# A change to a kernel

A Trainium2 kernel in Tile. Each change is traced through the code before it is run; then its result is given, and at the end why.

## The inputs

From the reference program:

~~~python
kernel_name = 'mk_conv_attn_hybrid_d2_conv_nchw128_a59702'
def setup_inputs(seed: int = 0):
    np.random.seed(seed)
    _w = jnp.asarray
    def _rec_inputs():
        import jax
        import jax.numpy as jnp
        _gk = jax.random.key(seed)
        x = -0.0006537 + 1.001 * jax.random.normal(jax.random.fold_in(_gk, 1), (8, 128, 48, 48), jnp.float32)
        return x
    x = _rec_inputs()
    def _L0_conv_setup():
        import jax, jax.numpy as jnp
        import numpy as np
        EMB = 16
        def _pos_table(side_len, d=EMB):
            pe = np.array([[p / np.power(10000.0, 2 * (j // 2) / d) for j in range(d)] if p != 0 else np.zeros(d) for p in range(side_len)])
            pe[1:, 0::2] = np.sin(pe[1:, 0::2])
            pe[1:, 1::2] = np.cos(pe[1:, 1::2])
            return jnp.asarray(pe, dtype=jnp.float32)
        def _pos_embeddings(side_len, d=EMB):
            t = _pos_table(side_len, d).reshape(d, side_len)
            px = jnp.broadcast_to(t[:, :, None], (d, side_len, side_len))
            py = jnp.broadcast_to(t[:, None, :], (d, side_len, side_len))
            return jnp.concatenate([px, py], axis=0)
        key = jax.random.key(seed)
        ks = jax.random.split(key, 7)
        B, C, S = (8, 128, 48)
        K = V = 128
        Cin = C + 2 * EMB
        sc = 0.02
        return {'x': jax.random.normal(ks[0], (B, C, S, S), dtype=jnp.float32), 'Wq': jax.random.normal(ks[1], (K, Cin), dtype=jnp.float32) * sc, 'bq': jax.random.normal(ks[2], (K,), dtype=jnp.float32) * sc, 'Wk': jax.random.normal(ks[3], (K, Cin), dtype=jnp.float32) * sc, 'bk': jax.random.normal(ks[4], (K,), dtype=jnp.float32) * sc, 'Wv': jax.random.normal(ks[5], (V, Cin), dtype=jnp.float32) * sc, 'bv': jax.random.normal(ks[6], (V,), dtype=jnp.float32) * sc}
    _L0_conv_all = _L0_conv_setup()
    _L0_conv_in = {k: v for k, v in _L0_conv_all.items() if k in ('Wq', 'bq', 'Wk', 'bk', 'Wv', 'bv', )}
    del _L0_conv_all
    def _L1_attn_setup():
        import jax, jax.numpy as jnp
        import numpy as np
        TEMPERATURE = 1.0
        key = jax.random.key(seed)
        x = jax.random.normal(key, (4, 4096, 128), dtype=jnp.float32)
        return {'x': x}
    _L1_attn_all = _L1_attn_setup()
    _L1_attn_in = {k: v for k, v in _L1_attn_all.items() if k in ()}
    del _L1_attn_all
    def _L1_ffn_setup():
        import jax, jax.numpy as jnp
        import numpy as np
        BN_EPS = 1e-05
        key = jax.random.key(seed)
        k1, k2, k3 = jax.random.split(key, 3)
        B, T, I, H = (64, 2048, 128, 128)
        x = jax.random.normal(k1, (B, T, I), dtype=jnp.float32)
        W = jax.random.normal(k2, (H, I), dtype=jnp.float32) * (1.0 / np.sqrt(I))
        V = jnp.linalg.qr(jax.random.normal(k3, (H, H), dtype=jnp.float32))[0]
        gamma = jnp.ones((H,), dtype=jnp.float32)
        beta = jnp.zeros((H,), dtype=jnp.float32)
        return {'x': x, 'W': W, 'V': V, 'gamma': gamma, 'beta': beta}
    _L1_ffn_all = _L1_ffn_setup()
    _L1_ffn_in = {k: v for k, v in _L1_ffn_all.items() if k in ('W', 'V', 'gamma', 'beta', )}
    del _L1_ffn_all
    return {
        "x": x,
        "L0_conv_Wq": _L0_conv_in["Wq"],
        "L0_conv_bq": _L0_conv_in["bq"],
        "L0_conv_Wk": _L0_conv_in["Wk"],
        "L0_conv_bk": _L0_conv_in["bk"],
        "L0_conv_Wv": _L0_conv_in["Wv"],
        "L0_conv_bv": _L0_conv_in["bv"],
        "L1_ffn_W": _L1_ffn_in["W"],
        "L1_ffn_V": _L1_ffn_in["V"],
        "L1_ffn_gamma": _L1_ffn_in["gamma"],
        "L1_ffn_beta": _L1_ffn_in["beta"],
    }
~~~

## The kernel

This version passes the check below. Parts that the changes do not touch are left out, as marked.

~~~python
import math
from collections import deque
from contextlib import ExitStack
from functools import partial
import numpy as np
import concourse.bass as bass
import concourse.tile as tile
from concourse import mybir
from concourse.bass import ds, ts
from concourse.masks import make_identity
from concourse._compat import with_exitstack
F32 = mybir.dt.float32
# ... lines 13 to 16 left out
DRAM = bass.MemoryType.DRAM
EMB = 16
NPE = 2 * EMB
GROUPS = 32
MASKED = -10000.0
SEGS = 96
SEG_GROUPS = 3
# ... lines 24 to 37 left out
    py = np.broadcast_to(t[:, None, :], (EMB, side, side))
    ones = np.ones((1, side, side), np.float32)
    return np.ascontiguousarray(np.concatenate([px, py, ones], axis=0).reshape(NPE + 1, side * side))
def position_parts(side):
    rows = position_rows(side)
    parts = np.zeros((NPE + 1, 2, side), np.float32)
# ... lines 44 to 47 left out
def general_path(ctx: ExitStack, tc: tile.TileContext, x, wq, bq, wk, bk, wv, bv, w_ffn, v_ffn, gamma, beta, pe, out):
    nc = tc.nc
    B, C, H, W = x.shape
    N = H * W
    P = 128
    assert C == P and N % P == 0
    NB = N // P
    CH = 512
    QC = 384
    NQ = N // QC
# ... lines 58 to 61 left out
    dpool = ctx.enter_context(tc.tile_pool(name="dram", bufs=1, space=DRAM))
    xs = cpool.tile([P, N, B], F32, tag="xs", name="xs")
    t2_d = dpool.tile([P, B, N], F32, tag="t2_d", name="t2_d")
# ... lines 65 to 83 left out
    with ExitStack() as actx:
        apool = actx.enter_context(tc.tile_pool(name="aconst", bufs=1))
# ... lines 86 to 90 left out
        work = actx.enter_context(tc.tile_pool(name="work", bufs=2))
        small = actx.enter_context(tc.tile_pool(name="small", bufs=3))
# ... lines 93 to 95 left out
        def psum_s(name):
            return ps_s.tile([P, CH], F32, tag="s", name=name)
# ... lines 98 to 134 left out
        wpT = apool.tile([NPE + 1, 3, P], F32, tag="wpT", name="wpT")
# ... lines 136 to 152 left out
        def pop(n=1):
            for _ in range(n):
                if pend:
                    pend.popleft()()
# ... lines 157 to 211 left out
        def causal_attention(b, q, k, vT):
# ... lines 213 to 215 left out
            done = [0]
# ... lines 217 to 246 left out
            def attend(i, ps, cs):
# ... lines 248 to 262 left out
                before = None
                for j in range(len(ch)):
# ... lines 265 to 268 left out
                    before = (j, pT)
# ... lines 270 to 277 left out
                on = work.tile([P, P], F32, tag="on", name=f"on_{b}_{i}")
# ... lines 279 to 290 left out
                    st = small.tile([P, 6], F32, tag="st", name=f"st_{b}_{i}")
# ... lines 292 to 305 left out
            before = None
            for i in range(NB):
# ... lines 308 to 313 left out
                before = (i, *exponentials(i, ss, nm))
# ... lines 315 to 319 left out
        def full_attention(b, xhT, xh, done):
            xt = xbuf[b]
            LAG = 2
            def tail(j, o, acc):
                c = {}
                cols = ts(j, QC)
                def residual():
# ... lines 327 to 331 left out
                    t2 = work.tile([P, QC], F32, tag="t2", name=f"t2_{b}_{j}")
# ... lines 333 to 338 left out
                        nc.tensor.transpose(tp[:, ts(g, P)], c["t2"][:, ts(g, P)], ident)
# ... lines 340 to 396 left out
        pop(len(pend))
    LS = N // SEGS
    TS = 8 * LS
    TZ = CH // B
    with ExitStack() as rctx:
        rc = rctx.enter_context(tc.tile_pool(name="rconst", bufs=1))
# ... lines 403 to 406 left out
        def load_t2(j):
            t2buf[j] = rp.tile([P, B, TS], F32, tag="t2r", name=f"t2r_{j}")
            nc.sync.dma_start(t2buf[j], t2_d[:, :, ts(j, TS)])
        load_t2(0)
        load_t2(1)
        mv = rc.tile([P, 2], F32, tag="bn_mv", name="bn_mv")
        nc.vector.bn_aggr(mv, stats)
        a = rc.tile([P, 1], F32, tag="bn_a", name="bn_a")
        rsqrt(rc, a, mv[:, 1:2], 1e-5, "bn")
        nc.vector.tensor_mul(a, a, gb[:, 0:1])
        c = rc.tile([P, 1], F32, tag="bn_c", name="bn_c")
        nc.vector.tensor_mul(c, mv[:, 0:1], a)
        nc.vector.tensor_sub(c, gb[:, 1:2], c)
        wa = rc.tile([P, P], F32, tag="wa", name="wa")
# ... lines 421 to 424 left out
        waT = rc.tile([P, P], F32, tag="waT", name="waT")
        nc.vector.tensor_copy(waT, pw[:, 0:P])
        crow = rc.tile([1, P], F32, tag="crow", name="crow")
        nc.vector.tensor_copy(crow, pw[0:1, P : 2 * P])
        orow = rc.tile([1, CH], F32, tag="orow", name="orow")
        nc.vector.memset(orow, 1.0)
        def inputs(j):
            z = ps_z.tile([P, TZ, B], F32, tag="z", name=f"z_{j}")
            nc.tensor.matmul(z, waT, xs[:, ts(j, TZ), :], start=True, stop=False)
            nc.tensor.matmul(z, crow, orow, start=False, stop=True)
            return z
        y0 = rc.tile([P, B], F32, tag="y0", name="y0")
# ... lines 437 to 439 left out
        for t in range(N):
            j, s = divmod(t, TZ)
            if s == 0:
                z = z_next
            if s == TZ // 2 and (j + 1) * TZ < N:
                z_next = inputs(j + 1)
            jj, ss = divmod(t, TS)
            if ss == 0:
                y = rp.tile([P, TS, B], F32, tag="y", name=f"y_{jj}")
                if (jj + 2) * TS < N:
# ... lines 450 to 453 left out
            if ss == TS - 1:
                o = rp.tile([P, LS, B, TS // LS], F32, tag="res", name=f"res_{jj}")
                nc.vector.tensor_add(
                    o, y.rearrange("p (s l) b -> p l b s", l=LS), t2buf.pop(jj).rearrange("p b (s l) -> p l b s", l=LS)
                )
                g, s0 = divmod(jj * TS // LS, SEGS // SEG_GROUPS)
                for l in range(LS):
                    nc.sync.dma_start(out[g, :, l, :, s0 : s0 + TS // LS], o[:, l])
class Chain:
    def __init__(self, steps, at):
        self.steps, self.at, self.done = deque(steps), at, 0
class Stream:
    HOP = 0.15
    def __init__(self):
        self.now, self.chains = 0.0, []
        self.free = {"DVE": 0.0, "ACT": 0.0, "POOL": 0.0}
    def spend(self, cost, ready=0.0):
        self.now = max(self.now, ready) + cost
        return self.now
    def then(self, at, ops):
        for engine, us in ops:
            if engine:
                at = max(at + self.HOP, self.free[engine]) + us
                self.free[engine] = at
            else:
                at += us
        return at + self.HOP
    def add(self, steps, after=0.0):
        chain = Chain(steps, self.now + after)
        self.chains.append(chain)
        return chain
    def run(self, chain):
        work, cost, ops = chain.steps.popleft()
        chain.done += 1
        if not chain.steps:
            self.chains.remove(chain)
        end = self.spend(cost, chain.at) if cost else max(self.now, chain.at)
        chain.at = self.then(end, ops)
        work()
    def tick(self):
        for _ in range(2):
            ready = [c for c in self.chains if c.at <= self.now]
            if not ready:
                return
            self.run(ready[0])
# ... lines 499 to 508 stand in the diff
        self.now = max(self.now, chain.at)
@with_exitstack
def fast_path(ctx: ExitStack, tc: tile.TileContext, x, pe, w_ffn, out, x_tok, w_qkv, w_pos, pe_rc, v_t, gamma_beta, flag):
    nc = tc.nc
    B, C, H, W = x.shape
    N = H * W
    P = 128
    assert C == P and N % P == 0
    NB = N // P
    CH = 512
    QC = 384
    NQ = N // QC
    QB = QC // P
    SCALE = 1.0 / math.sqrt(P)
    US = 4 / 2400.0
    x_v = x.rearrange("b c h w -> b c (h w)")
    cpool = ctx.enter_context(tc.tile_pool(name="const", bufs=1))
    dpool = ctx.enter_context(tc.tile_pool(name="dram", bufs=1, space=DRAM))
    LS = N // SEGS
    SG = SEGS // SEG_GROUPS
    SJ = QC // LS
    wx = cpool.tile([P, LS, B, SEGS], F32, tag="wx", name="wx")
# ... lines 531 to 536 stand in the diff
    ident = cpool.tile([P, P], F32, tag="ident", name="ident")
    make_identity(nc, ident)
    ones = cpool.tile([P, 1], F32, tag="ones", name="ones")
    nc.gpsimd.memset(ones, 1.0)
    mhalf = cpool.tile([P, QB], F32, tag="mhalf", name="mhalf")
    nc.gpsimd.memset(mhalf, -0.5)
    stats = cpool.tile([P, B * NQ, 6], F32, tag="stats", name="stats")
# ... lines 544 to 553 left out
    with ExitStack() as actx:
        apool = actx.enter_context(tc.tile_pool(name="aconst", bufs=1))
        big = actx.enter_context(tc.tile_pool(name="big", bufs=1))
        t1p = actx.enter_context(tc.tile_pool(name="t1p", bufs=NQ))
        pp = actx.enter_context(tc.tile_pool(name="pp", bufs=6))
        pbp = actx.enter_context(tc.tile_pool(name="pbp", bufs=2))
        tpool = actx.enter_context(tc.tile_pool(name="tpool", bufs=2))
        gpool = actx.enter_context(tc.tile_pool(name="gpool", bufs=3))
        qp = actx.enter_context(tc.tile_pool(name="qp", bufs=4))
        work = actx.enter_context(tc.tile_pool(name="work", bufs=2))
        work1 = actx.enter_context(tc.tile_pool(name="work1", bufs=1))
        small = actx.enter_context(tc.tile_pool(name="small", bufs=3))
        small2 = actx.enter_context(tc.tile_pool(name="small2", bufs=2))
# ... lines 567 to 569 left out
        def psum_s(name):
            return ps_s.tile([P, CH], F32, tag="s", name=name)
# ... lines 572 to 574 left out
        def chunk_tile(tag, name, holder=None, steps=0, bufs=2):
            if holder is not None:
                before = holders.setdefault(tag, deque([({}, 0)] * bufs))
                old, n = before.popleft()
                before.append((holder, steps))
                if "chain" in old:
                    st.advance(old["chain"], n)
            return (work if bufs == 2 else work1).tile([P, QC], F32, tag=tag, name=name)
# ... lines 583 to 585 left out
        def load_x(b, pieces=2):
            xbuf[b] = big.tile([P, N], F32, tag="x", name=f"x_{b}")
            for h in range(pieces):
                nc.sync.dma_start(xbuf[b][:, ts(h, N // pieces)], x_v[b, :, ts(h, N // pieces)])
# ... lines 590 to 601 left out
        nc.gpsimd.memset(triu, 1.0)
        nc.gpsimd.affine_select(
            out=triu, in_=triu, compare_op=ALU.is_ge, fill=0.0, base=0, pattern=[[1, P]], channel_multiplier=-1
        )
        shift = apool.tile([P, 1], F32, tag="shift", name="shift")
# ... lines 607 to 616 stand in the diff
        for h in range(2):
            nc.sync.dma_start(pe_sb[h][: NPE + 1, :], pe[:, ts(h, N // 2)])
        nc.sync.dma_start(w1, w_ffn)
        nc.sync.dma_start(vT_f, v_t)
        nc.sync.dma_start(gb, gamma_beta)
        def ffn_centred():
            s = small.tile([P, 1], F32, tag="gn_d", name="w_sum")
            nc.vector.tensor_reduce(s, w1, AX.X, ALU.add)
            nc.vector.tensor_scalar_mul(s, s, 1.0 / P)
            nc.vector.tensor_scalar(w1, w1, s, None, ALU.subtract)
        def ffn_turned():
# ... lines 628 to 630 left out
        same = apool.tile([P, R, SQ], F32, tag="same", name="same")
# ... lines 632 to 636 left out
        mine = apool.tile([P, NQ - 1, R, QB], F32, tag="mine", name="mine")
        nc.gpsimd.memset(mine, 1.0)
        nc.gpsimd.affine_select(
            out=mine, in_=mine, compare_op=ALU.is_ge, fill=0.0, base=0, pattern=[[0, NQ - 1], [-SQ, R], [0, QB]], channel_multiplier=1
        )
        nc.gpsimd.affine_select(
            out=mine, in_=mine, compare_op=ALU.is_ge, fill=0.0, base=SQ - 1, pattern=[[0, NQ - 1], [SQ, R], [0, QB]], channel_multiplier=-1
# ... lines 644 to 649 left out
        st = Stream()
        order = ExitStack()
        order.enter_context(tc.manual_schedule())
        EARLY = 3
        norm_of = {}
        def group_norm(b):
            xt = xbuf[b]
            c = {}
            def part1():
                gs = small2.tile([P, NQ, 6], F32, tag="gn_st", name=f"gn_st_{b}")
                for j in range(NQ):
# ... lines 661 to 664 left out
            def part2():
# ... lines 666 to 673 left out
                nc.vector.scalar_tensor_tensor(e, d, d, mv[:, 1:2], ALU.mult, ALU.add)
                c["mg"], c["e"] = mg, e
            def part3():
                tp = psum_t(f"gn_v_{b}")
                nc.tensor.matmul(tp[:, 0:1], grp, c["e"], start=True, stop=True)
                rs = small2.tile([P, 1], F32, tag="gn_rs", name=f"gn_rs_{b}")
# ... lines 680 to 687 stand in the diff
            ps = psum_s("pb_rc")
            for j in range(2):
                nc.tensor.matmul(
                    ps[:, ts(j, 2 * SIDE)], wpT[: NPE + 1, j, :], rc_sb[: NPE + 1, :], start=True, stop=True
                )
            nc.scalar.copy(rcs[:, 2 * SIDE : 6 * SIDE], ps[:, : 4 * SIDE])
# ... lines 694 to 700 stand in the diff
                k = QC // SIDE
                nc.gpsimd.tensor_add(
                    made[n][:, j, :].rearrange("p (i s) -> p i s", s=SIDE),
                    rc[:, j, ts(n, k)].unsqueeze(2).to_broadcast([P, k, SIDE]),
                    rc[:, j, SIDE:].unsqueeze(1).to_broadcast([P, k, SIDE]),
                )
            else:
                pe_c = pe_sb[n // (NQ // 2)][: NPE + 1, ts(n % (NQ // 2), QC)]
                ps = psum_s(f"pb_{n}_{j}")
                for m in range(0, QC, P):
                    nc.tensor.matmul(ps[:, ds(m, P)], pe_c[:, ds(m, P)], wpT[: NPE + 1, j, :], start=True, stop=True)
                nc.scalar.copy(made[n][:, j, :], ps[:, :QC])
            parts[n] += 1
            if parts[n] == 3:
# ... lines 715 to 735 stand in the diff
                    largest[b] = small2.tile([P, 2, NQ], F32, tag="largest", name=f"largest_{b}")
                mg, rs = norm_of[b]
                c["xn"] = chunk_tile("xn", f"xn_{b}_{n}", c, 4)
                nc.vector.tensor_scalar(c["xn"], xbuf[b][:, cols], mg, rs, ALU.subtract, ALU.mult)
            def part(j):
                def f():
                    xn = c["xn"]
                    ps = psum_s(f"pj_{b}_{n}_{j}")
# ... lines 744 to 748 left out
                    z = chunk_tile("z", f"z_{b}_{n}_{j}")
                    nc.vector.tensor_add(z, ps[:, :QC], c["pb"][:, j, :])
                    if j == 0:
                        queries[b, n] = qp.tile([P, QC], F32, tag="q", name=f"q_{b}_{n}")
                    dst = (queries[b, n], keys[b][:, cols], vals[b][:, cols])[j]
# ... lines 754 to 759 stand in the diff
                        if n == NQ - 1 and b + 1 < B:
                            st.add([(partial(load_x, b + 1), 0.0, [])], 5.0)
                return f
            def extremes():
                for i in range(2):
# ... lines 765 to 771 stand in the diff
            nc.vector.tensor_reduce(qk, largest[b], AX.X, ALU.max)
            nc.vector.tensor_mul(bound[:, b : b + 1], qk[:, 0:1], qk[:, 1:2])
        def moments(y, name, tag):
            mv = small.tile([P, QB, 2], F32, tag=f"mv_{tag}", name=f"mv_{name}")
            for g in range(QB):
# ... lines 777 to 794 left out
        def turned_back(src, name):
            tp = psum_t(name)
            out_ap = tp[:, :QC].rearrange("p (a g r) -> p g a r", a=R, g=QB)
            for g in range(QB):
                nc.tensor.transpose(out_ap[:, g], src[:, ts(g, P)], ident)
            return tp
        def turn_result(o, name, holder, blocks_first):
            ot = chunk_tile("o", f"ot_{name}", holder, 1)
# ... lines 803 to 809 left out
        def token_major(holder, ot, name, tag, steps):
            d = dpool.tile([P, QC], F32, tag=f"o_{tag}", name=f"o_d_{name}")
            def store():
                nc.sync.dma_start(d, ot)
            def load():
                holder["o"] = to = chunk_tile(tag, f"to_{name}", holder, steps, bufs=1)
# ... lines 816 to 818 left out
            return [(store, 0.0, [("", 5.0)]), (load, 0.0, [("", 5.0)])]
# ... lines 820 to 826 left out
        class Causal:
# ... lines 828 to 830 left out
            def items():
                chunks = []
                for j in range(NQ):
                    others, own = list(range(QB * j)), list(range(QB * j, QB * (j + 1)))
                    chunks.append(others[:QB] + own + others[QB:])
                return listed(chunks)
            @staticmethod
            def offset(j, m):
                return max(0, m - QB * j) * P
# ... lines 840 to 852 stand in the diff
                nc.tensor.matmul(s[:, off:QC], keys[b][:, ts(m, P)], queries[b, j][:, off:], start=True, stop=True)
                p = pp.tile([P, QC], F32, tag="p", name=f"p_{b}_{j}_{m}")
                nc.scalar.activation(p[:, off:], s[:, off:QC], AF.Exp, scale=SCALE)
                ops = [("ACT", 0.16 + (QC - off) * 0.00085)]
                if m >= QB * j:
                    nc.gpsimd.tensor_mul(p[:, off : off + P], p[:, off : off + P], triu)
                    ops.append(("POOL", 0.5))
                return p, st.then(st.spend((QC - off) * US), ops)
            def product(self, j, m, o, p, ready, first, last):
                b, off = self.b, self.offset(j, m)
                nc.tensor.matmul(o[:, off:QC], vals[b][:, ts(m, P)], p[:, off:], start=first, stop=last)
                st.spend((QC - off) * US, ready)
# ... lines 865 to 867 left out
                if self.sums[j][1] is None:
                    self.whose[j] = {}
                    a = chunk_tile("acc", f"acc_{b}_{j}", self.whose[j], 2 if CAUSAL_FAR and j < NQ - 1 else 1)
# ... lines 871 to 877 left out
                st.then(ready, [("DVE", 0.15 + (QC - off) * 0.00105)])
            def after(self, j, o):
                b = self.b
                cols = ts(j, QC)
                acc = self.sums.pop(j)[1]
                c = self.whose.pop(j)
                far = CAUSAL_FAR and j < NQ - 1
                if far:
                    ot = turn_result(o, f"c_{b}_{j}", c, False)
                    at = st.then(st.now, [("DVE", 0.57)])
                    through = token_major(c, ot, f"c_{b}_{j}", "toc", 5)
                else:
                    o_sb = chunk_tile("o", f"oc_{b}_{j}", c, 3)
                    nc.scalar.copy(by_block(o_sb), o[:, :QC].rearrange("p (a g r) -> p a g r", a=R, g=QB))
                    at = st.then(st.now, [("ACT", 0.5)])
# ... lines 893 to 895 left out
                def turn():
                    ta = chunk_tile("ta", f"ta_{b}_{j}", bufs=1)
                    nc.vector.transpose(ta, acc)
                    c["parts"] = small.tile([P, R * QB], F32, tag="parts", name=f"parts_{b}_{j}")
                    nc.vector.tensor_reduce(c["parts"], ta.rearrange("p (k c) -> p k c", c=SQ), AX.X, ALU.add)
                def sums():
                    tp = psum_t(f"dn_{b}_{j}")
                    k = R * QB
                    nc.tensor.matmul(tp[:, :k], same.rearrange("p a c -> p (a c)"), c["parts"], start=True, stop=True)
# ... lines 905 to 907 left out
                    nc.vector.tensor_reduce(ri, own.rearrange("p a g -> p g a"), AX.X, ALU.add)
                    nc.vector.reciprocal(ri, ri)
                    c["ri"] = ri
                def residual():
                    to = None if far else transposed(o_sb, f"oc_t_{b}_{j}")
                    for g in range(QB):
# ... lines 914 to 916 left out
                        nc.vector.scalar_tensor_tensor(
                            yg, block_of(c["o"], g) if far else to[:, ts(g, P)], c["ri"][:, g : g + 1], yg, ALU.mult, ALU.add
# ... lines 919 to 923 left out
                def normed():
                    if j == 0:
                        x_hat[b] = (
                            big.tile([P, NB, P], F32, tag="xhT", name=f"xhT_{b}"), big.tile([P, N], F32, tag="xh", name=f"xh_{b}")
# ... lines 928 to 930 left out
                def back():
                    tp = transposed(c["y"], f"tb_{b}_{j}")
                    nc.scalar.copy(x_hat[b][1][:, cols], tp[:, :QC])
                c["chain"] = normed_chunks[b, j] = st.add([
                    *through[:1],
                    (turn, 0.0, [("DVE", 1.05)]),
                    *through[1:],
                    (sums, 0.15, [("DVE", 0.55)]),
                    (residual, 0.0 if far else 0.35, [("DVE", 2.6)]),
                    (rooted, 0.0, [("POOL", 0.9)]),
                    (normed, 0.0, [("DVE", 1.1)]),
                    (back, 0.35, [("ACT", 0.5)]),
                ], max(at, st.free["DVE"]) + 0.2 - st.now)
        class Full:
            before = {}
            def __init__(self, b):
                self.b = b
                self.tsum, self.tiles, self.stored, self.loaded = {}, {}, {}, {}
                self.pairs = [(i, j) for j in range(NQ) for i in range(j)]
                self.used, self.to_store = 0, deque()
            @staticmethod
            def items():
                chunks = []
                for j in range(NQ):
                    behind = list(range(j + 1, NQ))
                    ahead = [("direct", QB * n + g) for n in ([0] + behind if j == 0 else behind + [j]) for g in range(QB)]
                    turn = [("turned", i, g) for i in range(j) for g in range(QB)]
# ... lines 958 to 971 left out
            def store(self):
                j, n, t, at = self.to_store.popleft()
                d = dpool.tile([P, R, QB * QB * SQ], F32, tag=f"e_{j}_{n}", name=f"e_{self.b}_{j}_{n}")
                nc.sync.dma_start(d, t.rearrange("p b j m r -> p b (j m r)"))
                self.stored[j, n] = d, max(at, st.now)
# ... lines 977 to 983 left out
            def turned(self, j, m, p, ready):
# ... lines 985 to 994 left out
                at = st.then(ready, [("DVE", 0.57)])
# ... lines 996 to 1004 left out
            def begin(self, j, what, first):
# ... lines 1006 to 1010 left out
                if first and b + 1 < B:
                    if j == 1:
                        norm_chain[b + 1] = st.add(group_norm(b + 1))
                    if j == NQ - 2:
                        st.finish(norm_chain[b + 1])
                        project(b + 1, 0)
                self.prefetch()
                if what[0] == "turned":
                    i, g = what[1:]
                    while (i, j) not in self.loaded:
                        while self.pairs[len(self.loaded)] not in self.stored:
                            self.store()
# ... lines 1023 to 1026 left out
                s = psum_s(f"s1_{b}_{j}_{m}")
# ... lines 1028 to 1030 left out
                return p, st.then(st.spend(QC * US), [("ACT", 0.58)])
            def product(self, j, what, o, p, ready, first, last):
# ... lines 1033 to 1039 left out
                else:
                    nc.tensor.matmul(o[:, :QC], xhT[:, what[1], :], p, start=first, stop=last)
                    st.then(ready, [("ACT", 0.2)])
                    if what[1] // QB > j:
                        self.turned(j, what[1], p, ready)
                st.spend(QC * US, ready)
            def after(self, j, o):
                b, rows, tsum = self.b, self.rows, self.tsum
                cols = ts(j, QC)
                c = {}
                last = b == B - 1 and j >= NQ - 2
                far = FULL_FAR and not (b == B - 1 and j >= NQ - 3)
                if far:
                    ot = turn_result(o, f"f_{b}_{j}", c, True)
                    at = st.then(st.now, [("DVE", 0.57)])
                    through = token_major(c, ot, f"f_{b}_{j}", "tof", 4)
                else:
                    o_sb = chunk_tile("o", f"of_{b}_{j}", c, 2)
                    nc.scalar.copy(o_sb, o[:, :QC])
                    at = st.then(st.now, [("ACT", 0.5)])
                    through = []
                F = len(through)
                def sums():
                    dn = small2.tile([P, QB], F32, tag="dn", name=f"dn_{b}_{j}")
                    nc.vector.tensor_reduce(dn, rows[:, QB * j : QB * (j + 1), : j + 1], AX.X, ALU.add)
                    n = NQ - 1 - j
                    if n:
# ... lines 1067 to 1072 left out
                        own = small2.tile([P, NQ - 1, R, QB], F32, tag="own", name=f"own_{b}_{j}")
# ... lines 1074 to 1077 left out
                        nc.vector.tensor_reduce(more, own[:, :n].rearrange("p n a g -> p g (n a)"), AX.X, ALU.add)
# ... lines 1079 to 1082 left out
                def residual():
                    tp = None if far else transposed(o_sb, f"of_t_{b}_{j}")
                    t2 = chunk_tile("t2", f"t2_{b}_{j}", c, 5 if last else 2 + F, bufs=1)
                    for g in range(QB):
                        aps = t2[:, ts(g, P)], t1_tok[b, j][:, ts(g, P)]
                        if far:
                            aps = [i.rearrange("p (k c) -> p k c", k=R) for i in aps]
                        nc.vector.scalar_tensor_tensor(
                            aps[0], block_of(c["o"], g) if far else tp[:, ts(g, P)], c["ri"][:, g : g + 1], aps[1], ALU.mult, ALU.add
                        )
                    c["t2"] = t2
                    c["mv"], c["ve"] = moments(t2, f"f{b}_{j}", "l2")
                    if not last:
                        c["tt"] = chunk_tile("turn", f"tt_{b}_{j}", c, 5 + F, bufs=1)
                        nc.vector.transpose(
                            c["tt"].rearrange("p (k g r) -> p g k r", k=R, g=QB), t2.rearrange("p (g k c) -> p g k c", g=QB, k=R)
                        )
                def rooted():
                    c["rs"] = roots[j % 2]
                    nc.gpsimd.tensor_tensor(c["rs"][:, :QB], c["ve"], mhalf, ALU.pow)
                    if b == B - 1 and j == NQ - 1:
                        idle(psum_s("idle_last"), 14)
                def turn_root():
                    nc.vector.transpose(roots_t[j % 2], c["rs"])
                def spread():
                    c["rs_d"] = dpool.tile([1, QC], F32, tag=f"rs_{j % 2}", name=f"rs_{b}_{j}")
# ... lines 1109 to 1111 left out
                    d = t2_d[:, b, cols].rearrange("(k c) (a f) -> a c k f", c=SQ, a=R)
                    for r in range(R):
                        nc.sync.dma_start(d[r], c["tt"][ts(r, SQ)].rearrange("c (k f) -> c k f", k=R))
                def fetch():
                    c["t2x"] = chunk_tile("t2x", f"t2x_{b}_{j}", c, 7 + F, bufs=1)
                    nc.sync.dma_start(c["t2x"], t2_d[:, b, cols])
# ... lines 1118 to 1126 stand in the diff
                    nc.vector.bn_stats(stats[:, b * NQ + j, :], c["scale"])
                def stored():
                    store()
                    nc.scalar.copy(wx[:, :, b, ts(j, SJ)], c["scale"].rearrange("p (s l) -> p l s", l=LS))
                def normed():
                    c["x2"] = chunk_tile("t2x", f"x2_{b}_{j}", c, 6, bufs=1)
# ... lines 1133 to 1145 stand in the diff
                    tp = turned_back(c["x2"], f"tx_{b}_{j}")
                    c["xc"] = chunk_tile("scale", f"xc_{b}_{j}", c, 7, bufs=1)
                    nc.scalar.copy(c["xc"], tp[:, :QC])
                def statistics():
                    tp = psum_t(f"wx_{b}_{j}")
                    nc.tensor.matmul(tp[:, :QC], w1T, c["xc"], start=True, stop=True)
                    if b == B - 1 and j == NQ - 1:
                        idle(psum_s("idle_last2"), 8)
# ... lines 1154 to 1165 stand in the diff
                    ]
                else:
                    steps = [
                        (turn_root, 0.0, [("DVE", 0.15)]),
                        (spread, 0.0, [("", 10.0)]),
                        (fetch, 0.0, [("", 9.0)]),
                        (product, QC * US, [("DVE", 1.0)]),
                        (stored, 0.0, [("ACT", 0.85)]),
                    ]
                c["chain"] = self.before["chain"] = st.add([
                    *through,
                    (sums, 0.15, [("DVE", 0.8)]),
                    (residual, 0.0 if far else 0.35, [("DVE", 3.2)]),
                    (rooted, 0.0, [("POOL", 0.9)]),
# ... lines 1180 to 1194 stand in the diff
        idle(psum_s("idle_m"), 4)
# ... lines 1196 to 1208 stand in the diff
            part, items = Causal(b), Causal.items()
            if b:
                for k in range(QB):
                    stream.insert(len(stream) - 2 * QB + k + 1, (part, *items[k]))
                items = items[QB:]
# ... lines 1214 to 1217 left out
        for n in range(len(stream) + LAG):
# ... lines 1219 to 1221 left out
            if n >= LAG:
# ... lines 1223 to 1225 left out
                part.product(j, what, o[part, j], *ready.pop(n - LAG), first, last)
                if last:
                    part.after(j, o.pop((part, j)))
# ... lines 1229 to 1233 left out
    G = SEG_GROUPS
    TZ = 2
    TO = [4] + [2] * (G - 1)
    assert LS * SEGS == N and WARM % TZ == 0 and LS % TO[0] == 0 and SG * B * TZ == CH
    with ExitStack() as rctx:
        rc = rctx.enter_context(tc.tile_pool(name="rconst", bufs=1))
        rst = [rctx.enter_context(tc.tile_pool(name=f"rst{g}", bufs=4 if g == 0 else 6)) for g in range(G)]
        rres = rctx.enter_context(tc.tile_pool(name="rres", bufs=6))
        rlast = rctx.enter_context(tc.tile_pool(name="rlast", bufs=4))
# ... lines 1243 to 1252 stand in the diff
        nc.gpsimd.memset(zero, 0.0)
        pw = ps_w.tile([P, CH], F32, tag="w", name="pw")
        zs = [deque() for _ in range(G)]
        banks = [deque() for _ in range(G)]
        for t in range(-WARM, -WARM + 2 * TZ, TZ):
            for g in range(G):
                z = ps_z[g].tile([P, TZ, B, SG], F32, tag="z", name=f"z_{g}_{t}")
                nc.tensor.matmul(z.rearrange("p t b s -> p (t b s)"), zero[:, :P], zero, start=True, stop=True)
                banks[g].append(z)
        idle(pw[:, 2 * P :], 8)
        mv = rc.tile([P, 2], F32, tag="bn_mv", name="bn_mv")
        nc.vector.bn_aggr(mv, stats)
        a = rc.tile([P, 1], F32, tag="bn_a", name="bn_a")
        rsqrt(rc, a, mv[:, 1:2], 1e-5, "bn")
        nc.vector.tensor_mul(a, a, gb[:, 0:1])
        c = rc.tile([P, 1], F32, tag="bn_c", name="bn_c")
        nc.vector.tensor_mul(c, mv[:, 0:1], a)
        nc.vector.tensor_sub(c, gb[:, 1:2], c)
        def inputs(g, t):
            z = banks[g].popleft() if banks[g] else ps_z[g].tile([P, TZ, B, SG], F32, tag="z", name=f"z_{g}_{t}")
            s0 = g * SG
            if t >= 0:
                nc.vector.tensor_scalar(z, wx[:, t : t + TZ, :, s0 : s0 + SG], a, c, ALU.mult, ALU.add)
            else:
                before = wx[:, LS + t : LS + t + TZ]
                if g:
                    nc.vector.tensor_scalar(z, before[:, :, :, s0 - 1 : s0 + SG - 1], a, c, ALU.mult, ALU.add)
                else:
                    nc.vector.tensor_scalar(z[:, :, :, 1:], before[:, :, :, : SG - 1], a, c, ALU.mult, ALU.add)
                    nc.vector.tensor_scalar(z[:, :, :, 0:1], before[:, :, :, 0:1], a, c, ALU.mult, ALU.add)
            return z
        prev, warm, y = [], [], [None] * G
        for g in range(G):
            y0 = rc.tile([P, B, SG], F32, tag=f"y0_{g}", name=f"y0_{g}")
            nc.gpsimd.memset(y0, 0.5)
            prev.append(y0)
            warm.append(rc.tile([P, B, SG], F32, tag=f"warm_{g}", name=f"warm_{g}"))
            zs[g].append(inputs(g, -WARM))
        d = rc.tile([P, G, B, SG], F32, tag="d", name="d")
        dm = rc.tile([P, G], F32, tag="dm", name="dm")
        def seams(g):
            n = SG if g < G - 1 else SG - 1
            nc.vector.tensor_sub(d[:, g, :, : SG - 1], prev[g][:, :, : SG - 1], warm[g][:, :, 1:])
            if n == SG:
                nc.vector.tensor_sub(d[:, g, :, SG - 1 :], prev[g][:, :, SG - 1 :], warm[g + 1][:, :, 0:1])
# ... lines 1298 to 1306 stand in the diff
        fl = rc.tile([1, 4], F32, tag="fl", name="fl")
        nc.vector.reduce_max(fl[:, 0:1], pw[0:1, :B], AX.X)
        nc.vector.tensor_scalar(fl[:, 1:2], fl[:, 0:1], LOGIT_BOUND / SCALE, None, ALU.is_gt)
        for t in range(-WARM, LS):
            s = t % TZ
            for g in range(G):
                if s == 0 and t + TZ < LS:
                    zs[g].append(inputs(g, t + TZ))
                so = t % TO[g]
                if so == 0:
                    y[g] = rst[g].tile([P, TO[g], B, SG], F32, tag="y", name=f"y_{g}_{t}")
# ... lines 1318 to 1321 left out
                prev[g] = to
                if t == -1 and g == 0:
                    nc.vector.memset(warm[0][:, :, 0:1], 0.0)
                if s == TZ - 1:
                    zs[g].popleft()
# ... lines 1327 to 1338 stand in the diff
        for k, (l0, g) in enumerate((l, g) for l in range(LM, LS, TZ) for g in range(G)):
            add_residual(g, l0, ys[g, l0])
            if k:
                continue
            nc.tensor.matmul(pw[0:1, P : P + 1], off, ones[:, 0:1], start=True, stop=True)
            nc.vector.tensor_scalar(flag, pw[0:1, P : P + 1], fl[:, 1:2], 0.5, ALU.add, ALU.is_gt)
# ... lines 1345 to 1358 left out
def kernel(**inputs):
# ... lines 1360 to 1363 left out
    for name in _INS:
        a = np.ascontiguousarray(inputs[name])
        arrays[f"in_{name}_dram"] = a
        args.append(nc.dram_tensor(f"in_{name}_dram", a.shape, mybir.dt.from_np(a.dtype), kind="ExternalInput").ap())
    shape = arrays["in_x_dram"].shape
    args.append(nc.inline_tensor(position_rows(shape[2]), name="position_rows").ap())
    B, C, H, W = shape
# ... lines 1371 to 1380 left out
    for name, a in more.items():
        arrays[f"in_{name}_dram"] = a = np.ascontiguousarray(a)
        laid.append(nc.dram_tensor(f"in_{name}_dram", a.shape, mybir.dt.from_np(a.dtype), kind="ExternalInput").ap())
    G, L = SEG_GROUPS, H * W // SEGS
    args.append(nc.dram_tensor("out_0_dram", (G, C, L, B, SEGS // G), F32, kind="ExternalOutput").ap())
# ... lines 1386 to 1389 left out
~~~

## The check

Each version is built for the chip and then run in the instruction-level simulator with its race detector on. The run must end, and the outputs must be finite and agree with the reference within bounds. A version can fail by a data race, a semaphore race, a deadlock, NaN or inf, wrong values, a read of memory that it has not written, or a refusal by the build. The simulator fills memory that was never written with NaN and refuses most reads of bytes that still belong to an earlier tile. Tile gives a tile its slot at its first write; tiles of one tag take their slots in the order in which the code first writes them, while other ready work may be reordered; a deadlock over slots is found when the kernel is built. The race detector takes semaphore waits and drains, with what follows from them, as order. Queue order serves between TensorE's matmuls and transposes, except in the row-tile case below; on another engine it does not order a compute instruction's write after an earlier compute instruction's read, whatever the distance. It also counts as data races, when nothing orders them, two engines on one PSUM bank and 32-partition quadrant, reads included; two matmuls from different row tiles of one tiling mode into one bank and quadrant; and two Pool instructions in which different Q7 cores both read or both write the same 16 partitions, the cores being counted from each operand's start partition. A wait on an engine's compute instruction covers its earlier compute instructions. Most reads of SBUF or PSUM bytes last written under another tensor's name are refused, padding included.

## Change 1, to the kernel above

~~~diff
--- before.py
+++ after.py
@@ -499,10 +499,6 @@
     def advance(self, chain, done):
         while chain.done < done:
             self.run(chain)
-    def reach(self, chain, done):
-        self.advance(chain, done)
-        if chain.done == done:
-            self.now = max(self.now, chain.at)
     def finish(self, chain):
         while chain.steps:
             self.run(chain)
@@ -531,6 +527,7 @@
     t2_d = dpool.tile([P, B, N], F32, tag="t2_d", name="t2_d")
     LM = LS - 4
     t2l_d = dpool.tile([P, LS - LM, B, SG], F32, tag="t2l_d", name="t2l_d")
+    t2s_d = dpool.tile([P, SEG_GROUPS - 1, B, LS, SG], F32, tag="t2s_d", name="t2s_d")
     posb_d = dpool.tile([P, NQ, 3, QC], F32, tag="posb_d", name="posb_d")
     SQ = 32
     R = P // SQ
@@ -607,10 +604,10 @@
         nc.gpsimd.memset(shift, LN_SHIFT)
         wT = apool.tile([P, 3, P], F32, tag="wT", name="wT")
         pe_sb = [gpool.tile([P, N // 2], F32, tag="g", name=f"pe_{h}") for h in range(2)]
-        wpT = tpool.tile([P, N // 2], F32, tag="t", name="wpT")[:, : 3 * P].rearrange("p (j c) -> p j c", j=3)
         SIDE = pe_rc.shape[-1]
         rcs = gpool.tile([P, N // 2], F32, tag="g", name="rcs")
         rc_sb = rcs[:, : 2 * SIDE]
+        wpT = rcs[:, 6 * SIDE : 6 * SIDE + 3 * P].rearrange("p (j c) -> p j c", j=3)
         nc.scalar.dma_start(wpT[: NPE + 1], w_pos)
         nc.scalar.dma_start(rc_sb[: NPE + 1, :], pe_rc.rearrange("k i s -> k (i s)"))
         nc.sync.dma_start(wT, w_qkv)
@@ -680,8 +677,8 @@
                 rsqrt(small2, rs, tp[:, 0:1], 1e-5, "gn")
                 norm_of[b] = c["mg"], rs
             return [(part1, 0.0, [("DVE", 3.6)]), (part2, 0.15, [("DVE", 0.6)]), (part3, 0.15, [("DVE", 0.15), ("POOL", 0.9)])]
-        keys, vals, queries, largest, projected = {}, {}, {}, {}, {}
-        pos, pos_loads, made, parts = {}, {}, {}, [0] * NQ
+        keys, vals, queries, largest, projected, ends = {}, {}, {}, {}, {}, {}
+        pos, pos_loads, made, making, parts = {}, {}, {}, {}, [0] * NQ
         rc = rcs[:, 2 * SIDE : 6 * SIDE].rearrange("p (j s) -> p j s", j=2)
         assert QC % SIDE == 0
         def position_sums():
@@ -694,7 +691,7 @@
         def positions(n, j):
             if n not in made:
                 if n < 2:
-                    pos[0, n] = made[n] = pbp.tile([P, 3, QC], F32, tag="pb", name=f"pb_0_{n}")
+                    made[n] = pbp.tile([P, 3, QC], F32, tag="pb", name=f"pb_0_{n}")
                 else:
                     made[n] = tpool.tile([P, 3 * QC], F32, tag="t", name=f"pb_0_{n}").rearrange("p (j c) -> p j c", j=3)
             if j < 2:
@@ -715,21 +712,22 @@
                 nc.sync.dma_start(posb_d[:, n], made[n])
         def load_positions(b, n):
             def f():
-                if b == 0:
-                    st.advance(making, 3 * (n - 1))
                 pos[b, n] = pbp.tile([P, 3, QC], F32, tag="pb", name=f"pb_{b}_{n}")
                 nc.sync.dma_start(pos[b, n], posb_d[:, n])
-            if b < B:
+            if 0 < b < B:
                 pos_loads[b, n] = st.add([(f, 0.0, [])], st.free["DVE"] - st.now)
         def project(b, n):
             cols = ts(n, QC)
             c = {}
             def normed():
                 if n > 1:
-                    st.finish(projected[b, n - 2])
+                    st.advance(projected[b, n - 2], 4)
+                    st.advance(ends[b, n - 2], 1)
                 if (b, n) in pos_loads:
                     st.finish(pos_loads[b, n])
-                c["pb"] = pos.pop((b, n))
+                if b == 0 and n:
+                    st.advance(making[n], 1 if n < 4 else 3)
+                c["pb"] = pos.pop((b, n)) if b else made[n]
                 if n == 0:
                     keys[b] = big.tile([P, N], F32, tag="k", name=f"k_{b}")
                     vals[b] = big.tile([P, N], F32, tag="vT", name=f"vT_{b}")
@@ -754,6 +752,12 @@
                     nc.vector.scalar_tensor_tensor(dst, z, 0.01, z, ALU.mult, ALU.max)
                     c[j] = dst
                     if j == 2:
+                        ends[b, n] = st.add([(extremes, 0.0, [("DVE", 1.1)])], 6.0)
+                        if b == 0 and 4 <= n + 2 < NQ:
+                            making[n + 2] = st.add([
+                                (partial(positions, n + 2, i), 0.0 if i < 2 else QC * US, [("POOL", 1.0) if i < 2 else ("ACT", 0.5)])
+                                for i in (2, 0, 1)
+                            ], 0.0)
                         load_positions(*divmod(b * NQ + n + 2, NQ))
                         if n + 1 < EARLY:
                             project(b, n + 1)
@@ -765,7 +769,6 @@
                     nc.vector.tensor_reduce(largest[b][:, i, n : n + 1], c[i], AX.X, ALU.max, apply_absolute_value=True)
             steps = [(normed, 0.0, [("DVE", 0.75)])]
             steps += [(part(j), QC * US, [("DVE", 0.0 if j < 2 else 3.4)]) for j in range(3)]
-            steps.append((extremes, 0.0, [("DVE", 1.1)]))
             c["chain"] = projected[b, n] = st.add(steps)
         def bounds(b):
             qk = small2.tile([P, 2], F32, tag="qk", name=f"qk_{b}")
@@ -840,13 +843,12 @@
             def begin(self, j, m, first):
                 b = self.b
                 if first:
-                    st.reach(projected[b, j], 4)
-                    if b == 0 and 0 < j < EARLY:
-                        idle(psum_s(f"idle_{j}"), 8)
+                    st.finish(projected[b, j])
                     if j + EARLY < NQ:
                         project(b, j + EARLY)
                     if j == NQ - 1:
-                        st.finish(projected[b, j])
+                        for n in range(NQ):
+                            st.advance(ends[b, n], 1)
                         bounds(b)
                 off = self.offset(j, m)
                 s = psum_s(f"s_{b}_{j}_{m}")
@@ -1118,9 +1120,8 @@
                     c["scale"] = chunk_tile("scale", f"scale_{b}_{j}", c, 8 + F, bufs=1)
                     nc.sync.dma_start(c["scale"], c["rs_d"][0].partition_broadcast(P))
                 def product():
-                    if j < SG // SJ:
-                        keep(c["t2x"])
-                        st.then(st.now, [("ACT", 0.85)])
+                    keep(c["t2x"])
+                    st.then(st.now, [("ACT", 0.85)])
                     tp = psum_t(f"wx_{b}_{j}")
                     nc.tensor.matmul(tp[:, :QC], w1T, c["t2x"], start=True, stop=True)
                     nc.vector.tensor_mul(c["scale"], tp[:, :QC], c["scale"])
@@ -1133,13 +1134,19 @@
                     normalize(c["x2"], c["t2"], c["mv"], c["rs"])
                 before = self.before.get("chain")
                 def keep(t2x):
+                    k = j % (SG // SJ)
                     if before is not None:
-                        st.finish(before)
-                    if j == 0:
-                        self.t2c = work1.tile([P, LS, SG], F32, tag="t2c", name=f"t2c_{b}")
-                    nc.scalar.copy(self.t2c[:, :, ts(j, SJ)], t2x.rearrange("p (s l) -> p l s", l=LS))
+                        st.advance(before, 7 if k else len(before.steps) + before.done)
+                    if k == 0:
+                        self.t2c = work1.tile([P, LS, SG], F32, tag="t2c", name=f"t2c_{b}_{j}")
+                    nc.scalar.copy(self.t2c[:, :, ts(k, SJ)], t2x.rearrange("p (s l) -> p l s", l=LS))
                 def store():
-                    if j == SG // SJ - 1:
+                    g, k = divmod(j, SG // SJ)
+                    if k < SG // SJ - 1:
+                        return
+                    if g:
+                        nc.sync.dma_start(t2s_d[:, g - 1, b], self.t2c)
+                    else:
                         nc.sync.dma_start(out[0, :, :LM, b, :], self.t2c[:, :LM])
                         nc.sync.dma_start(t2l_d[:, :, b, :], self.t2c[:, LM:])
                 def back():
@@ -1154,12 +1161,11 @@
                     nc.vector.bn_stats(stats[:, b * NQ + j, :], tp[:, :QC])
                     nc.scalar.copy(wx[:, :, b, ts(j, SJ)], tp[:, :QC].rearrange("p (s l) -> p l s", l=LS))
                 def keep_last():
-                    tt = chunk_tile("turn", f"tt_{b}_{j}", c, 4, bufs=1)
-                    nc.scalar.copy(tt, turned_back(c["t2"], f"tk_{b}_{j}")[:, :QC])
-                    nc.sync.dma_start(t2_d[:, b, cols], tt)
+                    keep(turned_back(c["t2"], f"tk_{b}_{j}")[:, :QC])
+                    store()
                 if last:
                     steps = [
-                        (keep_last, 0.35, [("ACT", 0.5)]),
+                        (keep_last, 0.35, [("ACT", 0.85)]),
                         (normed, 0.0, [("DVE", 1.1)]),
                         (back, 0.35, [("ACT", 0.5)]),
                         (statistics, QC * US, [("DVE", 0.55), ("ACT", 0.85)]),
@@ -1180,15 +1186,14 @@
                     *steps,
                 ], max(at, st.free["DVE"]) + 0.2 - st.now)
         norm_chain = {}
-        st.add([(ffn_centred, 0.0, [("DVE", 0.5)]), (ffn_turned, 0.12, [("DVE", 0.2)])], 40.0)
+        st.add([(ffn_centred, 0.0, [("DVE", 1.4)]), (ffn_turned, 0.12, [("DVE", 0.2)])], 60.0)
         def idle(tp, n):
             for _ in range(n):
                 nc.tensor.matmul(tp[:, :P], ident, ident, start=True, stop=True)
         idle(psum_s("idle"), 12)
         position_sums()
-        for n in range(2):
-            for j in range(2):
-                positions(n, j)
+        for j in range(2):
+            positions(0, j)
         idle(psum_s("idle_x"), 9)
         gn = st.add(group_norm(0))
         st.advance(gn, 2)
@@ -1196,13 +1201,13 @@
         st.finish(gn)
         idle(psum_s("idle_v"), 5)
         project(0, 0)
+        st.advance(projected[0, 0], 1)
+        for n in range(1, 4):
+            for j in range(2):
+                positions(n, j)
         st.advance(projected[0, 0], 3)
-        for n in range(2):
-            positions(n, 2)
-        making = st.add([
-            (partial(positions, n, j), 0.0 if j < 2 else QC * US, [("POOL", 1.0) if j < 2 else ("ACT", 0.5)])
-            for n in range(2, NQ) for j in (2, 0, 1)
-        ], 6.0)
+        positions(0, 2)
+        making.update({n: st.add([(partial(positions, n, 2), QC * US, [("ACT", 0.5)])], 1.0) for n in range(1, 4)})
         LAG = 3
         stream = []
         for b in range(B):
@@ -1243,10 +1248,10 @@
         ps_z = [rctx.enter_context(tc.tile_pool(name=f"ps_z{g}", bufs=2, space=PSUM)) for g in range(G)]
         ps_w = rctx.enter_context(tc.tile_pool(name="ps_w", bufs=1, space=PSUM))
         rctx.enter_context(tc.manual_schedule())
-        t2s = [None] + [rc.tile([P, B, SG * LS], F32, tag=f"t2s_{g}", name=f"t2s_{g}") for g in range(1, G)]
+        t2s = [None] + [rc.tile([P, B, LS, SG], F32, tag=f"t2s_{g}", name=f"t2s_{g}") for g in range(1, G)]
         for g in range(1, G):
             for b in range(0, B, 4):
-                nc.sync.dma_start(t2s[g][:, b : b + 4], t2_d[:, b : b + 4, ts(g, SG * LS)])
+                nc.sync.dma_start(t2s[g][:, b : b + 4], t2s_d[:, g - 1, b : b + 4])
         t2l = rc.tile([P, LS - LM, B, SG], F32, tag="t2l", name="t2l")
         nc.sync.dma_start(t2l, t2l_d)
         zero = rc.tile([P, CH], mybir.dt.bfloat16, tag="zero", name="zero")
@@ -1298,9 +1303,9 @@
             nc.vector.tensor_reduce(dm[:, g : g + 1], d[:, g, :, :n], AX.XY, ALU.max, apply_absolute_value=True)
         ys = {}
         def add_residual(g, l0, yt):
-            engine, pool = (nc.gpsimd, rres) if l0 < LM else (nc.vector, rlast)
+            engine, pool = (nc.gpsimd, rres) if l0 < LM - TZ else (nc.vector, rlast)
             r = pool.tile([P, TZ, B, SG], F32, tag="r", name=f"r_{g}_{l0}")
-            t2 = t2s[g].rearrange("p b (s l) -> p l b s", l=LS)[:, l0 : l0 + TZ] if g else t2l[:, l0 - LM : l0 - LM + TZ]
+            t2 = t2s[g].rearrange("p b l s -> p l b s")[:, l0 : l0 + TZ] if g else t2l[:, l0 - LM : l0 - LM + TZ]
             engine.tensor_add(r, yt, t2)
             nc.sync.dma_start(out[g, :, l0 : l0 + TZ], r)
         nc.tensor.matmul(pw[0:1, :B], ones[:, 0:1], bound, start=True, stop=True)
@@ -1327,12 +1332,14 @@
                     l0 = t + 1 - TZ
                     ys[g, l0] = y[g][:, so + 1 - TZ : so + 1]
                     if 0 <= l0 and (g or l0 >= LM):
-                        if l0 < LM:
+                        if l0 < LM - TZ:
                             add_residual(g, l0, ys[g, l0])
                     elif l0 >= 0 and so == TO[0] - 1:
                         nc.gpsimd.dma_start(out[0, :, t + 1 - TO[0] : t + 1], y[0], accum_op=ALU.add)
                 if t == LS - 1:
                     seams(g)
+                elif t == LM + 1 and g:
+                    add_residual(g, LM - TZ, ys[g, LM - TZ])
         off = rc.tile([P, 1], F32, tag="off", name="off")
         nc.vector.tensor_reduce(off, dm, AX.X, ALU.max)
         nc.vector.tensor_scalar(off, off, STATE_TOL, None, ALU.is_gt)
~~~

### Trace

1. Hunks in order.
 - `reach` is removed.
 - DRAM tile `t2s_d` [P, 2, B, LS, SG] is added.
 - `wpT` moves from a `tpool` slot into `rcs` columns.
 - `ends` and a dict `making` appear. `made[0]` and `made[1]` stay in `pbp`, and `pos` is no longer filled for b = 0.
 - `load_positions` skips b = 0, and `project` reads `made[n]` directly.
 - `extremes` becomes its own chain, advanced in `normed` and before `bounds`.
 - `keep` runs for every j, and `t2c` is taken at each even j.
 - `store` writes `t2s_d`, and `keep_last` uses `keep` and `store`.
 - The start-up order changes.
 - `t2s` takes layout [P, B, LS, SG].
 - `add_residual` at l0 = 18 moves to Vector and `rlast`.

2. Numbers: N = 2304, B = 8, LS = 24, SG = 32, QC = 384, SJ = 16, NQ = 6, SG // SJ = 2, LM = 20, SIDE = 48.

3. `wpT = rcs[:, 6 * SIDE : 6 * SIDE + 3 * P]` covers columns 288 to 671 of 1152. `rc_sb` is 0 to 95 and `nc.scalar.copy(rcs[:, 2 * SIDE : 6 * SIDE], ...)` writes 96 to 287, so they are disjoint. Matmuls read only rows `: NPE + 1`, which the `w_pos` DMA writes. `rcs` already had to live until the last Pool sum of n = 5, so holding `wpT` there adds little lifetime. Its 384 columns fit.

4. Does a reader of `made[n]` get there before the third part?
 - n = 0: `advance(projected[0, 0], 1)` runs `normed`, which binds `made[0]`. `positions(0, 0)` and `(0, 1)` were issued before it. `advance(..., 3)` runs parts 0 and 1. `positions(0, 2)` follows, and part 2 is the fourth step, still unrun.
 - n = 1 to 3: parts 0 and 1 are issued directly, and `making[n]` has one step, demanded by `advance(making[n], 1)`.
 - n = 4: `advance(projected[0, 2], 4)` runs first, so part 2 has created `making[4]`, and all three steps are then demanded. n = 5 goes the same way through n = 3.
 - `project(0, 1)` is created only inside part 2 of (0, 0), after `making.update`, so no key is missing.

5. Slots. `tpool` has two: `made[2]` and `made[3]`. `made[4]` is first written by `making[4]`, added in part 2 of chunk 2 after that chunk's last read of `c["pb"]`. The `posb_d` store of `made[2]` was issued when `parts[2]` reached 3. `made[5]` follows `made[3]` likewise. `pbp` has two: `made[0]` and `made[1]`, then `pos[1, 0]`, loaded from chunk (0, 4), long after chunk 0's reads. `posb_d[:, 0]` is written by then. No slot waits on a later reader.

6. Is `extremes` late for a reused `q` slot? `qp` has 4. `queries[b, n + 4]` comes after `normed` of n + 4, which follows `normed` of n + 2, and that one ran `advance(ends[b, n - 2], 1)`, which is ends[n]. For the next image, `bounds(b)` is preceded by all six `ends`. Each exists, because `finish(projected[b, 5])` has just run and the earlier chunks' chains were finished at their own j. `largest` is therefore fully written. The projection chain now has 4 steps, and the counts used are 1, 3 and 4, so no popleft meets an empty deque.

7. `keep` for ordinary chunks. A non-far chain is sums, residual, rooted, turn_root, spread, fetch, product, stored, so product is step 7. A far chain puts product at step 9, while `keep` asks only for 7 when k = 1. Could j = 1 write `self.t2c` before j = 0 allocated it? `fetch` of j = 1 calls `chunk_tile("t2x", ..., bufs=1)`, whose previous holder recorded `7 + F` = 9. Product of j = 0 has therefore run before fetch of j = 1. The count 7 is weak but covered.

8. Slot of `t2c` (one buffer). At k = 0 `advance(before, len(before.steps) + before.done)` finishes the previous chain, including `stored`, whose `store()` issues the DMA from the old tile. The new tile's first copy then waits only for an already issued DMA. The two copies fill `ts(0, 16)` and `ts(1, 16)`, all 32 columns, before the odd chunk's store. `t2s_d[:, g - 1, b]` is [P, 24, 32], matching `t2c`.

9. Last chunks, b = 7, j = 4 and 5. The chain is three steps plus keep_last, normed, back, statistics: 7 in all. For j = 5, `advance(before, 7)` asks for exactly the length of j = 4's chain. `turned_back(c["t2"], ...)[:, :QC]` has the column order formerly stored to `t2_d`, and `p (s l) -> p l s` splits 384 into 16 × 24. `store()` at j = 5 writes `t2s_d[:, 1, 7]`. Group 1 of image 7 comes from j = 3's `stored`, forced when j = 4 keeps. Every element that `t2s` reads is written.

10. A nested PSUM hold arises there. `keep(turned_back(...))` transposes into a `psum_t` tile before `keep` runs, and `keep` then finishes j = 3. That chain carries 10.0 and 9.0 us DMA allowances, so its product may well be pending. It takes `psum_t("wx_7_3")` while `tk_7_4` still awaits its ACT copy, issued later. With one `psum_t` buffer this would be a cycle; with two, `wx_7_3` takes the other slot. The `psum_t` definition and its buffer count are in left-out lines. For j = 5, `back` and `statistics` of j = 4 could nest too, but that short chain (about 9 us) should be over after a chunk of roughly 18 × 0.64 us. This place stays open.

11. Legality of that copy: ScalarE reads fp32 PSUM and writes SBUF, which the Trainium skill's PSUM page permits. The DMAs go SBUF to DRAM, never from PSUM.

12. Final phase. `t2s[g][:, b : b + 4]` and `t2s_d[:, g - 1, b : b + 4]` are both [P, 4, 24, 32]. The view `p b l s -> p l b s`, sliced at l0, gives [P, 2, B, SG] like `yt`. For g > 0, l0 = 0 to 16 go to Pool in the loop. l0 = 18 is recorded at t = 19 and added at t = 21 on Vector. l0 = 20 and 22 are added after the loop. No index is skipped or doubled. At t = 21 the l0 = 18 tile is one of 6 `rst` slots with only t = 20's newer. Group 0 has l0 < 20 by the accumulating DMA and 20, 22 from `t2l`. `rlast` sees 8 tiles in 4 slots, each freed by its issued output DMA.

13. `begin` now uses `finish`, which also moves `now`; the removed `idle` matmuls wrote only scratch. `ffn_centred` at 60 us still precedes the first full-attention product, as causal image 0 alone spends about 75 us.

14. Weighing: addresses, coverage and slot order close for the position, extremes, `t2s` and residual changes. The riskiest new access is `tk_7_4` held across j = 3's product; only a second `psum_t` slot carries it, and that line is not printed. The `t2c` reuse is closed by finishing `before` at k = 0. No certain fault follows from the printed lines, so a pass is forecast, with a slot deadlock as the main alternative.

Verdict before the run: it passes the check (chance of passing: 74 in 100).

### Result

The version passed the check. It also gave the right result on a Trainium2 chip.

## Why change 1 passed

A near version deadlocked:

~~~text
DeadlockException: Deadlock detected!
Tile pb_0_3_265 (needed by I-266, InstTensorTensor from kernel.py::699) is waiting for a slot of tag 't' of pool 'tpool' (bufs=2); all of that tag's slots are held by pb_0_2_262, wpT_145.
If the tiles on a line above must be live at the same time, raise bufs= for their tag or give some of them another tag.
  line 1393, in kernel: with tile.TileContext(nc) as tc:
~~~

From that version to this one:

~~~diff
--- before.py
+++ after.py
@@ -605,8 +605,8 @@
         wT = apool.tile([P, 3, P], F32, tag="wT", name="wT")
         pe_sb = [gpool.tile([P, N // 2], F32, tag="g", name=f"pe_{h}") for h in range(2)]
-        wpT = tpool.tile([P, N // 2], F32, tag="t", name="wpT")[:, : 3 * P].rearrange("p (j c) -> p j c", j=3)
         SIDE = pe_rc.shape[-1]
         rcs = gpool.tile([P, N // 2], F32, tag="g", name="rcs")
         rc_sb = rcs[:, : 2 * SIDE]
+        wpT = rcs[:, 6 * SIDE : 6 * SIDE + 3 * P].rearrange("p (j c) -> p j c", j=3)
         nc.scalar.dma_start(wpT[: NPE + 1], w_pos)
         nc.scalar.dma_start(rc_sb[: NPE + 1, :], pe_rc.rearrange("k i s -> k (i s)"))
@@ -758,5 +758,5 @@
                                 (partial(positions, n + 2, i), 0.0 if i < 2 else QC * US, [("POOL", 1.0) if i < 2 else ("ACT", 0.5)])
                                 for i in (2, 0, 1)
-                            ], 3.0)
+                            ], 0.0)
                         load_positions(*divmod(b * NQ + n + 2, NQ))
                         if n + 1 < EARLY:
~~~

The tightest place is `tpool`, `bufs=2`. The new start-up writes `made[2]` and `made[3]` through `positions(n, j)` for n = 1 to 3 before any `positions(n, 2)` runs. Each stays live until its third part, its chunk's reads through `c["pb"] = pos.pop((b, n)) if b else made[n]`, and its `posb_d` store. The weights `wpT` are still read by the matmuls of part 2 up to n = 5.

The near version kept `wpT` in tag `t`. Its message names `pb_0_2_262` and `wpT_145` as holders while `pb_0_3_265` waits: three live tiles, two slots. The waiting write is the InstTensorTensor, the Pool `tensor_add` of `positions`; under `manual_schedule` the reads that would release a slot come later.

Here `wpT = rcs[:, 6 * SIDE : 6 * SIDE + 3 * P]` puts the weights in columns 288 to 671 of `rcs`, disjoint from 0 to 95 and 96 to 287. Tag `g` has three slots for `pe_0`, `pe_1` and `rcs`. The other difference, 3.0 to 0.0, concerns chains n = 4 and 5 and is likely irrelevant.

The earlier passing kernel had `wpT` in `tpool` safely: n = 2 was completed and stored before n = 3 began, and chunks from n = 2 on read `pos` reloaded from `posb_d`, so `made[2]` freed its slot. The deciding rule, live tiles of a tag against its `bufs`, comes from code and message.

The trace in hindsight. The forecast was right. Step 5 decided it: `tpool` holds only `made[2]` and `made[3]`, with the reads of `made[2]` ending before `making[4]`. Step 3 placed `wpT` correctly, but never counted tag `g` (three tiles, three slots) nor said that leaving `wpT` in `tpool` would make three live tiles.

Step 10 is false in "a chunk of roughly 18 × 0.64 us": for j = 5 there are 18 products plus 3 direct scores, at least 21 × 0.64 = 13.44 us. Its "about 9 us" for j = 4's chain is low too: the listed costs add up to 10.59 us before any `HOP`. Its conclusion stands, since j = 5's own sums, residual and rooted also come before its `keep_last`. Step 14's "only a second `psum_t` slot carries it" is stated too strongly: the second slot is needed only if j = 3's product is still pending, which step 10 left open.

Steps 10 and 14 rested on the left-out `psum_t` definition. The pass settles that no slot cycle arises there, not how many buffers exist.

To carry over. To carry over: when a start-up order makes more tiles of one tag live together, count every live tile of that tag, long-lived constants included, up to its last read or write in issue order, against `bufs`; then count the tag of the buffer a constant moves to.
